# A change to a kernel

A Trainium2 kernel in raw Bass. Each change is traced through the code before it is run; then its result is given, and at the end why.

## The inputs

From the reference program:

~~~python
kernel_name = 'mk_conv_preact_d4_conv_nchw1024_r4_d78267'
~~~

The reference program's inputs, by name, type and shape:

~~~text
x: float32 [8, 256, 32, 32]
L0_conv_in_proj_w: float32 [768, 256]
L0_conv_in_proj_b: float32 [768]
L0_conv_dw_w: float32 [256, 1, 3]
L0_conv_dw_b: float32 [256]
L0_conv_dbc_w: float32 [34, 256]
L0_conv_dbc_b: float32 [34]
L0_conv_A_log: float32 [2, 8]
L0_conv_Dparam: float32 [2]
L0_conv_mobius: float32 [2, 4]
L0_conv_out_proj_w: float32 [256, 256]
L0_conv_out_proj_b: float32 [256]
L1_conv_gate_w: float32 [8, 256]
L1_conv_w1: float32 [8, 256, 256]
L1_conv_w2: float32 [8, 256, 256]
L1_conv_w3: float32 [8, 256, 256]
L2_conv_ow1: float32 [512, 256, 3, 3]
L2_conv_ob1: float32 [512]
L2_conv_w1: float32 [64, 256, 1, 1]
L2_conv_g1: float32 [64]
L2_conv_b1: float32 [64]
L2_conv_m1: float32 [64]
L2_conv_v1: float32 [64]
L2_conv_ow2: float32 [128, 64, 3, 3]
L2_conv_ob2: float32 [128]
L2_conv_w2: float32 [64, 64, 3, 3]
L2_conv_g2: float32 [64]
L2_conv_b2: float32 [64]
L2_conv_m2: float32 [64]
L2_conv_v2: float32 [64]
L2_conv_ow3: float32 [128, 64, 3, 3]
L2_conv_ob3: float32 [128]
L2_conv_w3: float32 [256, 64, 1, 1]
L2_conv_g3: float32 [256]
L2_conv_b3: float32 [256]
L2_conv_m3: float32 [256]
L2_conv_v3: float32 [256]
L3_conv_weights: float32 [256, 64]
~~~

## The kernel

This version passes the check below. Parts that the changes do not touch are left out, as marked.

~~~python
from contextlib import ExitStack
import concourse.bass as bass
from concourse import mybir
F32 = mybir.dt.float32
BF16 = mybir.dt.bfloat16
F32R = mybir.dt.float32r
ALU = mybir.AluOpType
ACT = mybir.ActivationFunctionType
AX = mybir.AxisListType.X
P = 128
B = 8
C = 256
KC = C // P
SIDE = 32
N = SIDE * SIDE
NT = N // P
HALF = 512
NH = N // HALF
PAD = SIDE + 2
HEADS = 2
S = 8
ROWS = 3 * S
DBC = 1 + 2 * S
E = 8
CM = 64
BLK = 32
NG = BLK // 4
UNITS = P // BLK
QUADS = P // (UNITS * 4)
CROWS = 80
IMGS = 4
EXPERT_IMGS = 4
LAST_IMGS = 4
PASS = 4
GN_EPS = 1e-5
BN_EPS = 1e-5
class Stage:
    def __init__(self, nc, ctx, tag):
        self.nc, self.ctx, self.tag, self.sems = nc, ctx, tag, {}
    def sb(self, name, shape, dt=F32):
        return self.ctx.enter_context(self.nc.sbuf_tensor(f"{self.tag}_{name}", shape, dt))
    def sem(self, name):
        if name not in self.sems:
            self.sems[name] = self.ctx.enter_context(self.nc.semaphore(f"{self.tag}_{name}"))
        return self.sems[name]
# ... lines 46 to 51 left out
        self.eng, self.sem, self.n = eng, sem, 0
# ... lines 53 to 64 left out
def norm_spread(nc, dve, st, link, moments, psum, m=0):
# ... lines 66 to 71 left out
def norm_end(nc, dve, st, moments, psum, m=0):
# ... lines 73 to 76 left out
def norm_stats_vector(nc, dve, st, link, x, stats, moments, psum, m=0):
# ... lines 78 to 80 left out
def norm_means_tensor(nc, pe, st, moments, average, psum, m=0):
# ... lines 82 to 84 left out
def norm_vars_tensor(nc, pe, st, moments, average, psum, m=0):
# ... lines 86 to 88 left out
def norm_stats_tensor(nc, pe, st, moments, average, psum, m=0):
    norm_means_tensor(nc, pe, st, moments, average, psum, m)
    norm_vars_tensor(nc, pe, st, moments, average, psum, m)
def norm_stats_pool(nc, pool, st, moments, minus_half, m=0):
# ... lines 93 to 104 left out
def build_scan_layer(nc, t, ps, xcur):
    with ExitStack() as ctx:
        st = Stage(nc, ctx, "l0")
        sem = st.sem
# ... lines 109 to 136 left out
            row = so.sb("row", [P, 2, HEADS, N])
# ... lines 138 to 274 left out
        rows = st.sb("rows", [P, NT, HEADS, ROWS])
# ... lines 276 to 287 left out
        seen = st.sb("seen", [P, 2, N])
        acc = st.sb("acc", [P, HEADS, N])
        silu_out, old_x, mixed, rest_y = dbx, acc, seen, dbx[:, 0, :]
        stored = [ctx.enter_context(nc.semaphore(f"l0_stored_{n}")) for n in ("even", "odd")]
# ... lines 292 to 300 left out
        def bank(g):
            return (6 + g % 2) * HALF
# ... lines 303 to 313 left out
        def scan_block(scan_b, prepare_b, norm_b, even):
            scan, prepare, norm = scan_b is not None, prepare_b is not None, norm_b is not None
            mine, other = (0, 1) if even else (1, 0)
            with nc.Block() as block:
# ... lines 318 to 353 left out
                def _(act):
                    def project(m, j):
# ... lines 356 to 358 left out
                        nc.scalar.activation(part, ps[:, bank(g):bank(g) + HALF], ACT.Silu,
                                             bias=in_b[:, m:m + 1]).then_inc(read(g), 1)
                        return g
                    def conv_silu(k):
                        act.wait_ge(sem("conv_ready"), k + 1)
                        nc.scalar.activation(xf[:, k, :], xf[:, k, :], ACT.Silu,
                                             bias=dw_b[:, k:k + 1]).then_inc(sem("xf_ready"), 1)
                    def turn(h, j):
# ... lines 367 to 421 left out
                    if scan:
# ... lines 423 to 427 left out
                        for j in range(NH):
                            for m in range(KC):
                                act.wait_ge(sem("out_projected"), j * KC + m + 1)
                                lo = m * N + j * HALF
                                nc.scalar.activation(silu_out[:, m, j * HALF:(j + 1) * HALF], ps[:, lo:lo + HALF], ACT.Silu,
                                                     bias=out_b[:, m:m + 1]).then_inc(sem("out_ready"), 1)
                @block.vector
                def _(dve):
                    link = Chain(dve, sem("dve_chain"))
                    tt, ts, stt = nc.vector.tensor_tensor, nc.vector.tensor_scalar, nc.vector.scalar_tensor_tensor
# ... lines 438 to 526 left out
                    if scan:
                        for h in range(HEADS):
                            if h:
                                skip_term(h)
                            for j in range(NH):
                                n = h * NH + j
                                dve.wait_ge(sem("y_high"), n + 1)
                                half = slice(j * HALF, (j + 1) * HALF)
# ... lines 535 to 540 left out
                    for h in range(HEADS if scan else 0):
                        for j in range(NH):
                            dve.wait_ge(sem("y_moved"), h * NH + j + 1)
                            lo = (4 + 2 * h + j) * HALF
                            half = slice(j * HALF, (j + 1) * HALF)
# ... lines 546 to 551 left out
                    if scan:
                        dve.wait_ge(sem("old_x_loaded"), 16)
                        for j in range(NH):
                            half = slice(j * HALF, (j + 1) * HALF)
# ... lines 556 to 560 left out
                def _(pe):
# ... lines 562 to 574 left out
                    def turn(h, j):
# ... lines 576 to 713 left out
def build_expert_layer(nc, t, ps, src, dst):
    with ExitStack() as ctx:
        st = Stage(nc, ctx, "l1")
        sem = st.sem
# ... lines 718 to 723 left out
        index = st.sb("index", [P, E])
        with ExitStack() as own:
# ... lines 726 to 733 left out
            with nc.Block() as block:
                @block.sync
                def _(sp):
# ... lines 737 to 739 left out
                    for to, of in loads:
                        sp.dma_start(to, of).then_inc(sem("loaded"), 16)
# ... lines 742 to 748 left out
                def _(dve):
                    for n, (i, k) in enumerate(pieces):
                        dve.wait_ge(sem("high_ready"), n + 1)
                        w = weights[i][0]
                        nc.vector.tensor_tensor(w[:, 1, k], staged[:, i, k], w[:, 0, k].bitcast(F32),
                                                ALU.subtract).then_inc(sem("low_ready"), 1)
# ... lines 755 to 780 left out
        bank = lambda i: ps[:, i * HALF:(i + 1) * HALF]
# ... lines 782 to 791 left out
        with nc.Fori(0, B // EXPERT_IMGS) as turn:
            b0 = turn * EXPERT_IMGS
            with nc.Block() as block:
                @block.sync
                def _(sp):
                    for m in range(EXPERT_IMGS + 1):
                        if m < EXPERT_IMGS:
                            if m >= 2:
                                sp.wait_ge(sem(f"stored{m - 2}"), 16)
                            sp.dma_start(x[:, m % 2], image(src, b0 + m)).then_inc(sem(f"x_loaded{m}"), 16)
                        if m:
                            sp.wait_ge(sem("new_x"), NH * KC * m)
                            sp.dma_start(image(dst, b0 + m - 1), x[:, (m - 1) % 2]).then_inc(sem(f"stored{m - 1}"), 16)
                    for m in range(max(0, EXPERT_IMGS - 2), EXPERT_IMGS):
                        sp.wait_ge(sem(f"stored{m}"), 16)
# ... lines 807 to 811 left out
                def _(act):
# ... lines 813 to 821 left out
                    for i, (m, j, e, f) in enumerate(steps):
                        for p in parts_at(i, ("exp", "copy0", "copy1")):
                            router(*p)
                        if f == 0:
# ... lines 826 to 828 left out
                            nc.scalar.activation(weight[:, (i // KC) % 2, :], bank(4), ACT.Copy).then_inc(sem("weight_ready"), 1)
# ... lines 830 to 832 left out
                        nc.scalar.activation(act1[:, i % 2, :], bank(i % 2), ACT.Gelu).then_inc(sem("gelu_ready"), 1)
                @block.vector
                def _(dve):
                    link = Chain(dve, sem("dve_chain"))
                    tt, ts, stt = nc.vector.tensor_tensor, nc.vector.tensor_scalar, nc.vector.scalar_tensor_tensor
                    def spread(v):
# ... lines 839 to 866 left out
                    def router(part, m):
# ... lines 868 to 878 left out
                        elif part == "shift":
# ... lines 880 to 882 left out
                            tt(prob[:, :, :], logits, spread(best[:, :, 0]), ALU.subtract).then_inc(sem("shifted"), 1)
# ... lines 884 to 886 left out
                    def new_x(k):
                        m, j, _, _ = steps[k]
                        dve.wait_ge(sem("down_done"), k + 1)
                        for c in range(KC):
                            part = x[:, m % 2, c, j * HALF:(j + 1) * HALF]
                            nc.vector.tensor_tensor(part, bank(5 + c), part, ALU.add).then_inc(sem("new_x"), 1)
# ... lines 893 to 910 left out
                def _(pe):
# ... lines 912 to 953 left out
                    def down(i):
# ... lines 955 to 964 left out
                    for i in range(len(steps)):
# ... lines 966 to 968 left out
                        if i >= 2:
                            down(i - 2)
                    down(len(steps) - 2)
                    down(len(steps) - 1)
            st.clear()
class Coordinates:
# ... lines 975 to 994 stand in the diff
        sem = st.sem
        ow = st.sb("ow", [P, 2, KC, 9, 2, C], F32R)
        ob = st.sb("ob", [P, 2 * KC])
        grid = st.sb("grid", [P, 2, N])
# ... lines 999 to 1001 left out
        with ExitStack() as own:
# ... lines 1003 to 1010 left out
            with nc.Block() as block:
# ... lines 1012 to 1024 left out
                def _(dve):
                    for i, (k, taps) in enumerate(pieces):
                        dve.wait_ge(sem("high_ready"), i + 1)
                        nc.vector.tensor_tensor(ow[:, 1, k, taps], staged[:, k, taps], ow[:, 0, k, taps].bitcast(F32),
                                                ALU.subtract).then_inc(sem("low_ready"), 1)
# ... lines 1030 to 1034 left out
                    pool.wait_ge(sem("const"), 2)
            st.clear()
        x = st.sb("x", [P, 2, KC, N])
# ... lines 1038 to 1043 stand in the diff
            b0 = turn * IMGS
            with nc.Block() as block:
                @block.sync
                def _(sp):
                    for m in range(2):
                        sp.dma_start(x[:, m], image(xcur, b0 + m)).then_inc(sem(f"x_loaded{m}"), 16)
                    for i, (m, k, y) in enumerate(kinds):
                        if k == 0 and y == 0:
                            sp.wait_ge(sem("steps_ready"), KC * (m + 1))
                            for kk in range(KC):
                                sp.dma_start(dense[bass.ds((b0 + m) * KC + kk, 1)].rearrange("a i p j -> (a p) i j"),
                                             x[:, m % 2, kk, :].rearrange("p (i j) -> p i j", j=SIDE))\
                                  .then_inc(sem(f"stored{m}"), 16)
                            if m + 2 < IMGS:
# ... lines 1058 to 1070 stand in the diff
                def _(pool):
                    link = Chain(pool, sem("pool_chain"))
                    for m in range(IMGS):
                        norm_stats_pool(nc, pool, st, moments, minus_half, m)
# ... lines 1075 to 1081 stand in the diff
                            nc.gpsimd.tensor_tensor(to[:, :, 1:SIDE], rows[:, :, 1:SIDE], rows[:, :, 0:SIDE - 1],
                                                    ALU.subtract).then_inc(sem("steps_ready"), 1)
                            pool.wait_ge(sem("steps_ready"), KC * m + k + 1)
                @block.vector
                def _(dve):
                    link = Chain(dve, sem("dve_chain"))
                    def norm(m):
                        dve.wait_ge(sem(f"x_loaded{m}"), 16)
                        xm = x[:, m % 2]
# ... lines 1091 to 1096 stand in the diff
                    norm(0)
# ... lines 1098 to 1107 stand in the diff
                            norm(m + 1)
                @block.tensor
                def _(pe):
                    norm_stats_tensor(nc, pe, st, moments, average, ps[:, 7 * HALF:8 * HALF], 0)
                    for i, (m, k, y) in enumerate(kinds):
                        if i >= 2:
                            pe.wait_ge(sem("coords_ready"), i - 1)
                        for j in range(NH):
# ... lines 1116 to 1119 left out
                            for n in range(KC * 9):
                                kk, tap = divmod(n, 9)
                                if k == 0 and y == 0 and j == 0 and tap == 0:
                                    pe.wait_ge(sem("split_ready"), KC * m + kk + 1)
                                for r, (a, c) in enumerate(PRODUCTS):
                                    ins = nc.tensor.matmul(ps[:, lo:lo + HALF], ow[:, a, kk, tap, y, k * P:(k + 1) * P],
                                                           padded_rows(pad[:, m, c, kk], j, tap), start=(n == 0 and r == 0),
# ... lines 1127 to 1172 stand in the diff
                    for r in range(4):
                        mine = slice(r * SIDE, (r + 1) * SIDE)
# ... lines 1175 to 1210 stand in the diff
                for r in range(2):
                    sp.wait_ge(sem(f"stored{r}"), 16 * sets)
            @block.scalar
            def _(act):
                def evacuate(r):
                    act.wait_ge(sem("folded"), QUADS * (r + 1))
# ... lines 1217 to 1264 stand in the diff
                                                   1.0, ps[:, lo:lo + 2 * HALF], ALU.min,
                                                   ALU.mult).then_inc(sem("weighted"), 1)
                for n in range(-2, Q):
                    if n >= 0:
# ... lines 1269 to 1302 stand in the diff
                    pe.wait_ge(sem("weighted"), 2 * (n + 1))
                    if g == 0 and n:
                        pe.wait_ge(sem("res_ready"), n // QUADS)
                    for r in range(4):
# ... lines 1307 to 1322 stand in the diff
    link(nc.vector.tensor_scalar(out[:, 2], cols[:, 3], BN_EPS, None, ALU.add))
    nc.vector.tensor_scalar(out[:, 2], out[:, 2], 1.0, None, ALU.mult).then_inc(sem("bn_var"), 1)
    dve.wait_ge(sem("bn_root"), count)
    link(nc.vector.tensor_tensor(out[:, 0], cols[:, 0], out[:, 3], ALU.mult))
    link(nc.vector.tensor_tensor(out[:, 1], cols[:, 2], out[:, 0], ALU.mult))
    link(nc.vector.tensor_tensor(out[:, 1], cols[:, 1], out[:, 1], ALU.subtract))
def stacked_taps():
    return [(dx, 0, P) for dx in range(3)] + [(dx, 2, CM) for dx in range(3)]
def stacked_conv(nc, operands, out, concurrent):
    for i, (dx, dy, rows) in enumerate(stacked_taps()):
        for j in range(NH):
            if rows == P or concurrent:
                base, lift = 0, 0
            else:
                base, lift = j * CM, j
            y0 = j * (HALF // SIDE) + dy - lift
            for r, (weights, stack) in enumerate(operands):
                ins = nc.tensor.matmul(out[j], weights[base:base + rows, i, :],
                                       stack[base:base + rows, y0:y0 + HALF // SIDE, dx:dx + SIDE],
                                       start=(i == 0 and r == 0), stop=(i == 5 and r == len(operands) - 1),
                                       skip_group_check=True)
    return ins
# ... lines 1345 to 1352 stand in the diff
    }
    for n in (2, 3):
        c[f"ow{n}"] = st.sb(f"ow{n}", [P, 2, 6, P], F32R)
        c[f"ob{n}"] = st.sb(f"ob{n}", [P, 1])
# ... lines 1357 to 1369 stand in the diff
            (c["grid"][0:CM, :], t["row_of"].partition_broadcast(CM)),
            (c["grid"][CM:P, :], t["col_of"].partition_broadcast(CM)),
            (c["wide"][:, :, :], t["wide"].rearrange("(k p) o -> p k o", p=P)),
        ]
        with nc.Block() as block:
# ... lines 1375 to 1388 left out
            def _(dve):
                link = Chain(dve, sem("dve_chain"))
                dve.wait_ge(sem("loaded"), 16 * len(loads))
                link(nc.vector.tensor_copy(c["spread"][:, :, :, :], spread_f[:, :, :, :]))
                for n in (2, 3):
                    link(split_pair(nc, link, c[f"ow{n}"][:, 0], c[f"ow{n}"][:, 1], ow_f[n][:, :, :]))
                for i, n in enumerate(norms):
                    batch_norm_setup(nc, dve, link, sem, cols[n], c[f"bn{n}"], i + 1)
        st.clear()
    return c
def build_middle(nc, ps, consts, gathered, dense, coords, whole, n):
    with ExitStack() as ctx:
        st = Stage(nc, ctx, f"o{n}")
        sem = st.sem
        w, ow, ob, bn = (consts[f"{name}{n}"] for name in ("w", "ow", "ob", "bn"))
        grid = consts["grid"]
        x = st.sb("x", [P, PASS, KC, N] if n == 2 else [P, PASS, PAD, PAD])
        stack = st.sb("stack", [P, PASS, PAD, PAD])
# ... lines 1407 to 1412 stand in the diff
                     buf[CM:P, :, PAD - 2, 1:PAD - 1])
            for part in parts:
                nc.vector.memset(part, 0.0).then_inc(sem("border"), 1)
        rows = HALF // SIDE
        with nc.Fori(0, B // PASS) as turn:
            b0 = turn * PASS
            with nc.Block() as block:
                @block.sync
                def _(sp):
                    for m in range(PASS):
# ... lines 1423 to 1426 left out
                        else:
                            src = gathered[bass.ds(b * CM, CM), :].rearrange("p (y w) -> p y w", w=SIDE)
                            for r in range(2):
                                sp.dma_start(x[r * CM:(r + 1) * CM, m, 1 - r:SIDE + 1 - r, 1:SIDE + 1], src)\
                                  .then_inc(sem(f"x_loaded{m}"), 16)
                    for m in range(PASS):
                        b = b0 + m
                        sp.wait_ge(sem("steps_ready"), m + 1)
                        part = slice(m % 2 * CM, (m % 2 + 1) * CM)
# ... lines 1436 to 1450 stand in the diff
                    link = Chain(pool, sem("pool_chain"))
                    link(nc.gpsimd.memset(down[:, :, 0], 0.0))
                    pool.wait_ge(sem("border"), 5 * (n - 1))
                    for m in range(PASS):
# ... lines 1455 to 1460 stand in the diff
                @block.scalar
                def _(act):
                    for m in range(PASS):
# ... lines 1464 to 1474 left out
                def _(dve):
                    link = Chain(dve, sem("dve_chain"))
                    for buf in (stack, x) if n == 3 else (stack,):
                        zero_border(buf)
                    def split(m):
                        dve.wait_ge(sem("h_ready"), 4 * (m + 1))
                        if m >= 2:
                            dve.wait_ge(sem("offsets_ready"), m - 1)
# ... lines 1483 to 1497 stand in the diff
                    def conv(m):
                        pe.wait_ge(sem(f"x_loaded{m}"), 16 if n == 2 else 32)
# ... lines 1500 to 1502 left out
                        halves = [ps[j * CM:(j + 1) * CM, lo:lo + HALF] for j in range(NH)]
# ... lines 1504 to 1511 left out
                    def offsets(m):
                        pe.wait_ge(sem("pair_ready"), m + 1)
                        if m >= 2:
                            pe.wait_ge(sem("coords_ready"), m - 1)
# ... lines 1516 to 1526 left out
def build_last(nc, ps, consts, xcur, gathered, out):
    with ExitStack() as ctx:
        st = Stage(nc, ctx, "l3")
        sem = st.sem
# ... lines 1531 to 1538 left out
        with nc.Fori(0, B // LAST_IMGS) as turn:
            b0 = turn * LAST_IMGS
            with nc.Block() as block:
                @block.sync
                def _(sp):
                    for i in range(LAST_IMGS):
                        sp.dma_start(h[:, i, :], gathered[bass.ds((b0 + i) * CM, CM), :]).then_inc(sem(f"h_loaded{i}"), 16)
                        sp.dma_start(x[:, i], image(xcur, b0 + i)).then_inc(sem(f"x_loaded{i}"), 16)
                    for i in range(LAST_IMGS):
                        sp.wait_ge(sem("new_x"), KC * (i + 1))
                        sp.dma_start(image(out, b0 + i), x[:, i]).then_inc(sem("stored"), 16)
                    sp.wait_ge(sem("stored"), 16 * LAST_IMGS)
# ... lines 1551 to 1562 left out
                def _(dve):
# ... lines 1564 to 1575 left out
                    def add_last(i, m):
                        dve.wait_ge(sem("last_ready"), KC * i + m + 1)
                        tt(x[:, i, m, :], ps[:, (m + 1) * N:(m + 2) * N], x[:, i, m, :], ALU.add).then_inc(sem("new_x"), 1)
# ... lines 1579 to 1631 left out
def kernel_program(nc, t, out):
    with ExitStack() as ctx:
        def dram(name, shape, dt=F32):
            return nc.dram_tensor(name, shape, dt, kind="Internal").ap()
        ps = ctx.enter_context(nc.psum_tensor("ps", [P, 8 * HALF], F32))
# ... lines 1637 to 1643 stand in the diff
        build_offsets_1(nc, t, ps, xcur, dense, coords, whole)
        with ExitStack() as kept:
            consts = load_constants(nc, Stage(nc, kept, "l2"), t)
            build_gather(nc, ps, consts, dense, coords, whole, gathered, B * C // P, "g1")
            build_middle(nc, ps, consts, gathered, dense, coords, whole, 2)
# ... lines 1649 to 1652 left out
def constants():
# ... lines 1654 to 1658 left out
    col = lambda v: np.ascontiguousarray(v.reshape(NT, P).T.astype(np.float32))
    gx, gy = lin[tok % SIDE], lin[tok // SIDE]
    p = np.arange(P)
    sel_rows = np.zeros((3 * ROWS, ROWS, P), np.float32)
    for q in range(ROWS):
        sel_rows[q::ROWS, q, :] = 1
# ... lines 1665 to 1687 stand in the diff
        "average": (p[None, :] // 8 == p[:, None] // 8).astype(np.float32) / 8,
        "ident": np.eye(P, dtype=np.float32),
# ... lines 1690 to 1738 left out
~~~

## The check

Each version is built for the chip and then run in the instruction-level simulator with its race detector on. The run must end, and the outputs must be finite and agree with the reference within bounds. A version can fail by a data race, a semaphore race, a deadlock, NaN or inf, wrong values, a read of memory that it has not written, or a refusal by the build. The simulator fills memory that was never written with NaN and refuses most reads of bytes that still belong to an earlier tile.

## Change 1, to the kernel above

~~~diff
--- before.py
+++ after.py
@@ -975,20 +975,26 @@
     def __init__(self, st, parts):
         self.pos = st.sb("pos", [parts, 2, N])
         self.parts2 = st.sb("parts2", [parts, 2, 2, N], F32R)
-    def vector(self, nc, link, i, off, bias, grid):
+    def vector(self, nc, link, i, off, bias, grid, columns):
         stt, ts = nc.vector.scalar_tensor_tensor, nc.vector.tensor_scalar
-        high, low = (self.parts2[:, i % 2, j, :] for j in range(2))
         pos = self.pos[:, i % 2, :]
         link(stt(pos, off, bias, grid, ALU.add, ALU.add))
-        link(ts(pos, pos, 0.0, float(SIDE - 1), ALU.max, ALU.min))
-        link(nc.vector.tensor_copy(high, pos))
-        return nc.vector.tensor_tensor(low, pos, high.bitcast(F32), ALU.subtract)
+        clipped = ts(pos, pos, 0.0, float(SIDE - 1), ALU.max, ALU.min)
+        if columns is None:
+            return clipped
+        link(clipped)
+        high, low = (self.parts2[columns, i % 2, j, :] for j in range(2))
+        link(nc.vector.tensor_copy(high, pos[columns]))
+        return nc.vector.tensor_tensor(low, pos[columns], high.bitcast(F32), ALU.subtract)
     def stored(self, rows, i):
         return self.parts2[rows, i % 2, :, :].bitcast(F32)
 def padded_rows(pad, j, tap):
     dy, dx = divmod(tap, 3)
     rows = HALF // SIDE
     return pad[:, j * rows + dy:j * rows + dy + rows, dx:dx + SIDE]
+def ramp_base(nc, link, out, rows):
+    link(nc.vector.tensor_reduce(out, rows[:, 0:SIDE - 1, :].rearrange("p y w -> p w y"), AX, ALU.add))
+    return nc.vector.scalar_tensor_tensor(out, rows[:, SIDE - 1, :], -float(SIDE - 2), out, ALU.mult, ALU.add)
 def build_offsets_1(nc, t, ps, xcur, dense, coords, whole):
     with ExitStack() as ctx:
         st = Stage(nc, ctx, "o1")
@@ -1038,6 +1044,7 @@
         stats = st.sb("stats", [P, KC, 6 * NH])
         moments = st.sb("moments", [P, KC, 8])
         down = st.sb("down", [P, N])
+        base = st.sb("base", [P, 2, KC, SIDE])
         co = Coordinates(st, P)
         kinds = [(m, k, y) for m in range(IMGS) for k in range(KC) for y in range(2)]
         with nc.Fori(0, B // IMGS) as turn:
@@ -1058,13 +1065,14 @@
                                 sp.wait_ge(sem(f"stored{m}"), 16 * KC)
                                 sp.dma_start(x[:, m % 2], image(xcur, b0 + m + 2)).then_inc(sem(f"x_loaded{m + 2}"), 16)
                         sp.wait_ge(sem("coords_ready"), i + 1)
-                        sp.dma_start(coords[bass.ds((b0 + m) * KC + k, 1), y, :, :, :].rearrange("a p s n -> (a p) s n"),
-                                     co.stored(slice(0, P), i)).then_inc(sem(f"coords_stored{i}"), 16)
-                        if y == 0:
+                        if y == 1:
+                            sp.dma_start(coords[bass.ds((b0 + m) * KC + k, 1), :, :, :].rearrange("a p s n -> (a p) s n"),
+                                         co.stored(slice(0, P), i)).then_inc(sem(f"coords_stored{i}"), 16)
+                        else:
                             sp.dma_start(whole[bass.ds((b0 + m) * KC + k, 1)].rearrange("a j p n -> (a p) j n"),
                                          co.pos[:, i % 2, :].rearrange("p (j n) -> p j n", j=NH)).then_inc(sem(f"coords_stored{i}"), 16)
                     for i, (m, k, y) in enumerate(kinds):
-                        sp.wait_ge(sem(f"coords_stored{i}"), 16 * (2 - y))
+                        sp.wait_ge(sem(f"coords_stored{i}"), 16)
                     for m in range(IMGS):
                         sp.wait_ge(sem(f"stored{m}"), 16 * KC)
                 @block.gpsimd
@@ -1075,7 +1083,7 @@
                         pool.wait_ge(sem("split_ready"), KC * (m + 1))
                         for k in range(KC):
                             xk = x[:, m % 2, k, :]
-                            link(nc.gpsimd.tensor_copy(down[:, 0:SIDE], xk[:, 0:SIDE]))
+                            link(nc.gpsimd.tensor_copy(down[:, 0:SIDE], base[:, m % 2, k, :]))
                             link(nc.gpsimd.tensor_tensor(down[:, SIDE:N], xk[:, SIDE:N], xk[:, 0:N - SIDE], ALU.subtract))
                             rows, to = (v.rearrange("p (y w) -> p y w", w=SIDE) for v in (down[:, :], xk))
                             link(nc.gpsimd.tensor_copy(to[:, :, 0], rows[:, :, 0]))
@@ -1091,6 +1099,7 @@
                         norm_stats_vector(nc, dve, st, link, xm, stats, moments, ps[:, 7 * HALF:8 * HALF], m)
                         for k in range(KC):
                             link(normalise(nc, xm[:, k, :], xm[:, k, :], moments, k))
+                            link(ramp_base(nc, link, base[:, m % 2, k, :], xm[:, k, :].rearrange("p (y w) -> p y w", w=SIDE)))
                             inner = [pad[:, m, i, k, 1:SIDE + 1, 1:SIDE + 1] for i in range(2)]
                             split_pair(nc, link, inner[0], inner[1], xm[:, k, :].rearrange("p (y w) -> p y w", w=SIDE))\
                                 .then_inc(sem("split_ready"), 1)
@@ -1098,10 +1107,11 @@
                     for i, (m, k, y) in enumerate(kinds):
                         dve.wait_ge(sem("offsets_ready"), i + 1)
                         if i >= 2:
-                            dve.wait_ge(sem(f"coords_stored{i - 2}"), 16 * (2 - y))
+                            dve.wait_ge(sem(f"coords_stored{i - 2}"), 16)
                         lo = (i % 2) * N
                         col = 2 * k + y
-                        co.vector(nc, link, i, ps[:, lo:lo + N], ob[:, col:col + 1], grid[:, y, :])\
+                        co.vector(nc, link, i, ps[:, lo:lo + N], ob[:, col:col + 1], grid[:, y, :],
+                                  slice(0, P) if y else None)\
                           .then_inc(sem("coords_ready"), 1)
                         dve.wait_ge(sem("coords_ready"), i + 1)
                         if k == 0 and y == 0 and m + 1 < IMGS:
@@ -1127,46 +1137,39 @@
                                                            stop=(n == KC * 9 - 1 and r == 2))
                         ins.then_inc(sem("offsets_ready"), 1)
             st.clear()
-def channel_of(h, c):
-    return h if c == 0 else 2 + 3 * h + c - 1
 def build_gather(nc, ps, consts, dense, coords, whole, gathered, sets, tag):
     with ExitStack() as ctx:
         st = Stage(nc, ctx, tag)
         sem = st.sem
-        spread, fold, index = (consts[name] for name in ("spread", "fold", "index"))
-        KB, VB, PB, SB = 3, 2, 2, 3
+        spread, fold, index, clamp = (consts[name] for name in ("spread", "fold", "index", "clamp"))
+        VB, PB, SB = 2, 2, 5
         coord = st.sb("coord", [CROWS, 2, 4, N], F32R)
-        img = st.sb("img", [P, 2, QUADS // 2, 8, SIDE])
-        kw = st.sb("kw", [P, KB, 4, HALF])
+        img = st.sb("img", [P, 2, QUADS, 4, SIDE])
+        rows = st.sb("rows", [P, SB, 4, HALF])
         vw = st.sb("vw", [P, VB, 4, HALF])
         prod = st.sb("prod", [P, PB, 4, HALF])
         res = st.sb("res", [P, 2, HALF])
-        rows = st.sb("rows", [P, SB, 3, HALF])
         quads = [(s, j, g) for s in range(sets) for j in range(NH) for g in range(QUADS)]
         Q, PER_SET = len(quads), NH * QUADS
         bank = lambda i: ps[:, i * HALF:(i + 1) * HALF]
         RING, FOLD_BANK, ROW_BANK = 3, 3, 4
-        ring, at = [], {}
-        def turn_tasks(n):
-            order = [("v", n + 1, 0), ("v", n + 1, 1), ("v", n + 1, 2), ("k", n + 2, 0), ("v", n + 1, 3)]
-            return [t for t in order if 0 <= t[1] < Q]
-        for n in range(-2, Q):
-            for task in turn_tasks(n):
-                at[task] = len(ring)
-                ring.append(task)
+        def send_row(eng, q, r, half):
+            s, j, g = quads[q]
+            lo = r * SIDE + 4 * g
+            eng.dma_start(rows[r * SIDE:(r + 1) * SIDE, q % SB].rearrange("p c n -> p (c n)"),
+                          whole[s, j, lo:lo + 4].rearrange("q n -> (q n)").partition_broadcast(SIDE))\
+               .then_inc(sem(f"{half}_rows_sent{q % SB}"), 16)
+        def await_rows(eng, q):
+            for half in ("even", "odd"):
+                eng.wait_ge(sem(f"{half}_rows_sent{q % SB}"), 32 * (q // SB + 1))
         with nc.Block() as block:
             @block.sync
             def _(sp):
-                def send_rows(q):
-                    s, j, g = quads[q]
+                def send_even(q):
                     if q >= SB:
-                        sp.wait_ge(sem("sent_relu"), q - SB + 1)
-                    t, h = divmod(g, 2)
-                    for r in (0, 2, 1, 3):
-                        lo = r * SIDE + 8 * t + channel_of(h, 1)
-                        sp.dma_start(rows[r * SIDE:(r + 1) * SIDE, q % SB].rearrange("p c n -> p (c n)"),
-                                     whole[s, j, lo:lo + 3].rearrange("q n -> (q n)").partition_broadcast(SIDE))\
-                          .then_inc(sem(f"rows_sent{q % SB}"), 16)
+                        sp.wait_ge(sem("rows_summed"), q - SB + 1)
+                    for r in range(2):
+                        send_row(sp, q, r, "even")
                 def load_image(s):
                     if s >= 2:
                         sp.wait_ge(sem("rows_summed"), PER_SET * (s - 1))
@@ -1175,36 +1178,30 @@
                         sp.dma_start(img[mine, s % 2].rearrange("p t q j -> p (t q j)"),
                                      dense[s, :, mine, :].rearrange("i q j -> i (q j)")).then_inc(sem(f"img_loaded{s % 2}"), 16)
                 def load_columns(s, r):
+                    if s >= 2:
+                        sp.wait_ge(sem("ring_filled"), 4 * PER_SET * (s - 1))
                     sp.dma_start(coord[16 * r:16 * (r + 1), s % 2].bitcast(F32),
-                                 coords[s, 1, r * SIDE:(r + 1) * SIDE].rearrange("(t q) s n -> (q s) t n", t=4))\
+                                 coords[s, r * SIDE:(r + 1) * SIDE].rearrange("(t q) s n -> (q s) t n", t=4))\
                       .then_inc(sem(f"coord_loaded{s % 2}"), 16)
-                def load_rows(s):
-                    for t in range(4):
-                        sp.dma_start(coord[CM:CROWS, s % 2, t].bitcast(F32),
-                                     coords[s, 0].rearrange("(r t q) s n -> t r q s n", r=4, t=4)[t, :, 0:2]
-                                     .rearrange("r q s n -> r (q s) n")).then_inc(sem(f"coord_loaded{s % 2}"), 16)
                 def store(r):
                     s, j = divmod(r, NH)
                     sp.wait_ge(sem("res_ready"), r + 1)
                     sp.dma_start(gathered[s * P:(s + 1) * P, j * HALF:(j + 1) * HALF],
                                  res[:, r % 2, :]).then_inc(sem(f"stored{r % 2}"), 16)
-                send_rows(0)
+                send_even(0)
                 for r in range(4):
                     load_columns(0, r)
-                load_rows(0)
                 load_image(0)
-                send_rows(1)
-                send_rows(2)
+                for q in range(1, SB):
+                    send_even(q)
                 for q in range(SB, Q):
-                    send_rows(q)
+                    send_even(q)
                     s, part = divmod(q, PER_SET)
                     if s + 1 < sets:
-                        if part == 7:
+                        if part == 8:
                             load_image(s + 1)
-                        if 8 <= part < 12:
-                            load_columns(s + 1, part - 8)
-                        if part == 12:
-                            load_rows(s + 1)
+                        if 9 <= part < 13:
+                            load_columns(s + 1, part - 9)
                     if q % QUADS == SB + 2 and q >= QUADS:
                         store(q // QUADS - 1)
                 store(sets * NH - 1)
@@ -1217,48 +1214,50 @@
                     if r >= 2:
                         act.wait_ge(sem(f"stored{r % 2}"), 16 * (r // 2))
                     nc.scalar.activation(res[:, r % 2, :], bank(FOLD_BANK), ACT.Copy).then_inc(sem("res_ready"), 1)
-                for n in range(-2, Q):
-                    for task in turn_tasks(n):
-                        kind, q, c = task
-                        a = at[task]
-                        act.wait_ge(sem("ring_filled"), a + 1)
-                        if kind == "k":
-                            to = kw[:, q % KB, c, :]
-                            if q >= KB:
-                                act.wait_ge(sem("rows_summed"), q - KB + 1)
-                        else:
-                            to = vw[:, q % VB, c, :]
-                            if q >= VB:
-                                act.wait_ge(sem("weighted"), 2 * (q - VB + 1))
-                        nc.scalar.activation(to, bank(a % RING), ACT.Relu, bias=index[:, 0:1]).then_inc(sem("ring_read"), 1)
+                for n in range(-1, Q):
+                    if n + 1 < Q:
+                        for r in range(4):
+                            act.wait_ge(sem("ring_filled"), 4 * (n + 1) + r + 1)
+                            if r == 0 and n + 1 >= VB:
+                                act.wait_ge(sem("weighted"), 2 * (n + 1 - VB) + 1)
+                            if r == 2 and n + 1 >= VB:
+                                act.wait_ge(sem("weighted"), 2 * (n + 1 - VB) + 2)
+                            nc.scalar.activation(vw[:, (n + 1) % VB, r, :], bank((4 * (n + 1) + r) % RING), ACT.Relu,
+                                                 bias=index[:, 0:1]).then_inc(sem("ring_read"), 1)
                     if n >= QUADS and n % QUADS == 0:
                         evacuate(n // QUADS - 1)
                 evacuate(sets * NH - 1)
             @block.gpsimd
             def _(pool):
+                def send_odd(q):
+                    if q >= SB:
+                        pool.wait_ge(sem("rows_summed"), q - SB + 1)
+                    for r in range(2, 4):
+                        send_row(pool, q, r, "odd")
+                nc.gpsimd.memset(coord[CM:CROWS, :, :, :].bitcast(F32), 0.0).then_inc(sem("coord_zero"), 1)
+                pool.wait_ge(sem("coord_zero"), 1)
+                for q in range(SB):
+                    send_odd(q)
                 for q in range(Q):
-                    for c in range(4):
-                        if c == 0:
-                            pool.wait_ge(sem("ring_read"), at["k", q, 0] + 1)
-                        else:
-                            pool.wait_ge(sem("sent_relu"), q + 1)
-                        part = kw[:, q % KB, c, :]
-                        nc.gpsimd.tensor_scalar(part, part, 1.0, 0.0, ALU.min, ALU.max).then_inc(sem("clamped"), 1)
+                    await_rows(pool, q)
+                    part = rows[:, q % SB, 0, :]
+                    nc.gpsimd.tensor_scalar(part, part, clamp[:, 0:1], clamp[:, 1:2], ALU.max,
+                                            ALU.min).then_inc(sem("first_clamped"), 1)
+                    if q + SB - 2 >= SB and q + SB - 2 < Q:
+                        send_odd(q + SB - 2)
             @block.vector
             def _(dve):
-                def relu(q):
-                    dve.wait_ge(sem(f"rows_sent{q % SB}"), 64 * (q // SB + 1))
-                    if q >= KB:
-                        dve.wait_ge(sem("rows_summed"), q - KB + 1)
-                    nc.vector.tensor_scalar(kw[:, q % KB, 1:4, :].rearrange("p c n -> p (c n)"),
-                                            rows[:, q % SB].rearrange("p c n -> p (c n)"), index[:, 0:1], 0.0, ALU.add,
-                                            ALU.max).then_inc(sem("sent_relu"), 1)
+                def clamp_rows(q):
+                    await_rows(dve, q)
+                    part = rows[:, q % SB, 1:4, :].rearrange("p c n -> p (c n)")
+                    nc.vector.tensor_scalar(part, part, clamp[:, 0:1], clamp[:, 1:2], ALU.max,
+                                            ALU.min).then_inc(sem("rest_clamped"), 1)
                 def weigh(n, half):
                     if half == 0:
                         dve.wait_ge(sem("rows_summed"), n + 1)
                         if n >= PB:
                             dve.wait_ge(sem("folded"), n - PB + 1)
-                    dve.wait_ge(sem("ring_read"), at["v", n, 2 * half + 1] + 1)
+                    dve.wait_ge(sem("ring_read"), 4 * n + 2 * half + 2)
                     lo = (ROW_BANK + 2 * half) * HALF
                     nc.vector.scalar_tensor_tensor(prod[:, n % PB, 2 * half:2 * half + 2, :].rearrange("p r n -> p (r n)"),
                                                    vw[:, n % VB, 2 * half:2 * half + 2, :].rearrange("p r n -> p (r n)"),
@@ -1269,34 +1268,34 @@
                         weigh(n, 0)
                         weigh(n, 1)
                     if n + 2 < Q:
-                        relu(n + 2)
+                        clamp_rows(n + 2)
             @block.tensor
             def _(pe):
-                def spread_step(task):
-                    kind, q, c = task
-                    a = at[task]
+                def spread_step(q, r):
+                    a = 4 * q + r
                     s, j, g = quads[q]
                     t, h = divmod(g, 2)
                     if a >= RING:
                         pe.wait_ge(sem("ring_read"), a - RING + 1)
-                    if j == 0 and g == 0:
-                        pe.wait_ge(sem(f"coord_loaded{s % 2}"), 128 * (s // 2 + 1))
-                    nc.tensor.matmul(bank(a % RING), spread[:, h, c if kind == "v" else 4, :],
+                    if j == 0 and g == 0 and r == 0:
+                        pe.wait_ge(sem(f"coord_loaded{s % 2}"), 64 * (s // 2 + 1))
+                    nc.tensor.matmul(bank(a % RING), spread[:, h, r, :],
                                      coord[:, s % 2, t, j * HALF:(j + 1) * HALF], start=True,
                                      stop=True).then_inc(sem("ring_filled"), 1)
                 def rows_step(n):
                     s, j, g = quads[n]
                     if j == 0 and g == 0:
                         pe.wait_ge(sem(f"img_loaded{s % 2}"), 64 * (s // 2 + 1))
-                    pe.wait_ge(sem("clamped"), 4 * (n + 1))
+                    pe.wait_ge(sem("first_clamped"), n + 1)
+                    pe.wait_ge(sem("rest_clamped"), n + 1)
                     if n:
                         pe.wait_ge(sem("weighted"), 2 * n)
                     for c in range(4):
                         for r in range(4):
                             mine = slice(r * SIDE, (r + 1) * SIDE)
                             lo = (ROW_BANK + r) * HALF
-                            ins = nc.tensor.matmul(ps[c * SIDE:(c + 1) * SIDE, lo:lo + HALF], img[mine, s % 2, g // 2, channel_of(g % 2, c), :],
-                                                   kw[mine, n % KB, c, :], start=True, stop=True)
+                            ins = nc.tensor.matmul(ps[c * SIDE:(c + 1) * SIDE, lo:lo + HALF], img[mine, s % 2, g, c, :],
+                                                   rows[mine, n % SB, c, :], start=True, stop=True)
                     ins.then_inc(sem("rows_summed"), 1)
                 def fold_step(n):
                     s, j, g = quads[n]
@@ -1307,16 +1306,17 @@
                         ins = nc.tensor.matmul(ps[r * SIDE:(r + 1) * SIDE, FOLD_BANK * HALF:(FOLD_BANK + 1) * HALF],
                                                fold[:, g, :], prod[:, n % PB, r, :], start=(g == 0), stop=(g == QUADS - 1))
                     ins.then_inc(sem("folded"), 1)
-                for n in range(-2, Q):
-                    tasks = turn_tasks(n)
+                pe.wait_ge(sem("coord_zero"), 1)
+                for n in range(-1, Q):
                     if n >= 0:
                         rows_step(n)
-                    for task in tasks[:3]:
-                        spread_step(task)
+                    if n + 1 < Q:
+                        for r in range(3):
+                            spread_step(n + 1, r)
                     if n >= 1:
                         fold_step(n - 1)
-                    for task in tasks[3:]:
-                        spread_step(task)
+                    if n + 1 < Q:
+                        spread_step(n + 1, 3)
                 fold_step(Q - 1)
         st.clear()
 def batch_norm_setup(nc, dve, link, sem, cols, out, count):
@@ -1345,8 +1345,8 @@
 def load_constants(nc, st, t):
     sem = st.sem
     c = {
-        "spread": st.sb("spread", [CROWS, 2, 5, P], F32R), "fold": st.sb("fold", [P, QUADS, BLK]),
-        "index": st.sb("index", [P, 1]),
+        "spread": st.sb("spread", [CROWS, 2, 4, P], F32R), "fold": st.sb("fold", [P, QUADS, BLK]),
+        "index": st.sb("index", [P, 1]), "clamp": st.sb("clamp", [P, 2]),
         "w2": st.sb("w2", [P, KC, CM]), "w3": st.sb("w3", [P, 6, CM]), "w4": st.sb("w4", [CM, C]),
         "grid": st.sb("grid", [P, N]), "wide": st.sb("wide", [P, KC, C]), "average": st.sb("average", [P, P]),
         "minus_half": st.sb("minus_half", [P, 4]), "bn4": st.sb("bn4", [P, 4, KC]),
@@ -1357,13 +1357,13 @@
         c[f"bn{n}"] = st.sb(f"bn{n}", [P, 4, 1])
     norms = (2, 3, 4)
     with ExitStack() as own:
-        spread_f = own.enter_context(nc.sbuf_tensor("spread_f", [CROWS, 2, 5, P], F32))
+        spread_f = own.enter_context(nc.sbuf_tensor("spread_f", [CROWS, 2, 4, P], F32))
         ow_f = {n: own.enter_context(nc.sbuf_tensor(f"ow_f{n}", [P, 6, P], F32)) for n in (2, 3)}
         cols = {n: own.enter_context(nc.sbuf_tensor(f"bn_cols{n}", [P, 4, c[f"bn{n}"].shape[2]], F32)) for n in norms}
         loads = [
             (spread_f[:, :, :, :], t["sel_spread"]), (cols[2][0:CM, :, 0], t["bn1"]), (cols[2][CM:P, :, 0], t["bn1"]),
             (cols[3][0:CM, :, 0], t["bn2"]), (cols[3][CM:P, :, 0], t["bn2"]), (cols[4][:, :, :], t["bn3"]),
-            (c["fold"][:, :, :], t["sel_fold"]), (c["index"][:, :], t["one_minus_index"]),
+            (c["fold"][:, :, :], t["sel_fold"]), (c["index"][:, :], t["one_minus_index"]), (c["clamp"][:, :], t["row_clamp"]),
             (c["w2"][:, :, :], t["w_2"].rearrange("(k p) c -> p k c", p=P)), (c["w3"][:, :, :], t["w_3"]),
             (c["w4"][:, :], t["w_4"]), (ow_f[2][:, :, :], t["ow2"]), (ow_f[3][:, :, :], t["ow3"]),
             (c["ob2"][:, :], t["ob2"]), (c["ob3"][:, :], t["ob3"]), (c["average"][:, :], t["average"]),
@@ -1407,6 +1407,7 @@
         pair = st.sb("pair", [P, 2, 2, PAD, PAD], F32R)
         down = st.sb("down", [CM, SIDE, SIDE + 1])
         step = st.sb("step", [CM, PASS, N])
+        base = st.sb("base", [CM, PASS, SIDE])
         co = Coordinates(st, P)
         def zero_border(buf):
             parts = (buf[:, :, :, 0], buf[:, :, :, PAD - 1], buf[0:CM, :, 0, 1:PAD - 1], buf[:, :, PAD - 1, 1:PAD - 1],
@@ -1436,15 +1437,14 @@
                         sp.dma_start(dense[bass.ds(turn * (PASS // 2) + m // 2, 1), :, part, :].rearrange("a i p j -> (a p) i j"),
                                      step[:, m, :].rearrange("p (i j) -> p i j", j=SIDE)).then_inc(sem("stored"), 16)
                         sp.wait_ge(sem("coords_ready"), m + 1)
-                        for y in range(2):
-                            half = slice(m % 2 * CM, (m % 2 + 1) * CM)
-                            sp.dma_start(coords[bass.ds(turn * (PASS // 2) + m // 2, 1), y, half, :, :]
-                                         .rearrange("a p s n -> (a p) s n"),
-                                         co.stored(slice(y * CM, (y + 1) * CM), m)).then_inc(sem(f"coords_stored{m}"), 16)
+                        half = slice(m % 2 * CM, (m % 2 + 1) * CM)
+                        sp.dma_start(coords[bass.ds(turn * (PASS // 2) + m // 2, 1), half, :, :]
+                                     .rearrange("a p s n -> (a p) s n"),
+                                     co.stored(slice(CM, P), m)).then_inc(sem(f"coords_stored{m}"), 16)
                         sp.dma_start(whole[bass.ds(turn * (PASS // 2) + m // 2, 1), :, half, :].rearrange("a j p n -> (a p) j n"),
                                      co.pos[0:CM, m % 2, :].rearrange("p (j n) -> p j n", j=NH)).then_inc(sem(f"coords_stored{m}"), 16)
                     for m in range(PASS):
-                        sp.wait_ge(sem(f"coords_stored{m}"), 48)
+                        sp.wait_ge(sem(f"coords_stored{m}"), 32)
                     sp.wait_ge(sem("stored"), 16 * PASS)
                 @block.gpsimd
                 def _(pool):
@@ -1455,6 +1455,8 @@
                         pool.wait_ge(sem("h_ready"), 4 * (m + 1))
                         link(nc.gpsimd.tensor_tensor(down[:, :, 1:SIDE + 1], stack[0:CM, m, 1:SIDE + 1, 1:SIDE + 1],
                                                      stack[0:CM, m, 0:SIDE, 1:SIDE + 1], ALU.subtract))
+                        pool.wait_ge(sem("base_ready"), m + 1)
+                        link(nc.gpsimd.tensor_copy(down[:, 0, 1:SIDE + 1], base[:, m, :]))
                         nc.gpsimd.tensor_tensor(step[:, m, :].rearrange("p (y w) -> p y w", w=SIDE), down[:, :, 1:SIDE + 1],
                                                 down[:, :, 0:SIDE], ALU.subtract).then_inc(sem("steps_ready"), 1)
                         pool.wait_ge(sem("steps_ready"), m + 1)
@@ -1483,15 +1485,17 @@
                         else:
                             dve.wait_ge(sem("border"), 5 * (n - 1))
                         split_pair(nc, link, pair[:, m % 2, 0], pair[:, m % 2, 1], stack[:, m]).then_inc(sem("pair_ready"), 1)
+                        ramp_base(nc, link, base[:, m, :], stack[0:CM, m, 1:SIDE + 1, 1:SIDE + 1]).then_inc(sem("base_ready"), 1)
                     split(0)
                     for m in range(PASS):
                         if m + 1 < PASS:
                             split(m + 1)
                         dve.wait_ge(sem("offsets_ready"), m + 1)
                         if m >= 2:
-                            dve.wait_ge(sem(f"coords_stored{m - 2}"), 48)
+                            dve.wait_ge(sem(f"coords_stored{m - 2}"), 32)
                         lo = (4 + 2 * (m % 2)) * HALF
-                        co.vector(nc, link, m, ps[:, lo:lo + N], ob[:, 0:1], grid[:, :]).then_inc(sem("coords_ready"), 1)
+                        co.vector(nc, link, m, ps[:, lo:lo + N], ob[:, 0:1], grid[:, :], slice(CM, P))\
+                          .then_inc(sem("coords_ready"), 1)
                         dve.wait_ge(sem("coords_ready"), m + 1)
                 @block.tensor
                 def _(pe):
@@ -1637,7 +1641,7 @@
         xcur = dram("xcur", (B, C, N))
         dense = dram("dense", (B * C // P, SIDE, P, SIDE))
         gathered = dram("gathered", (B * C, N))
-        coords = dram("coords", (B * C // P, 2, P, 2, N))
+        coords = dram("coords", (B * C // P, P, 2, N))
         whole = dram("whole", (B * C // P, NH, P, HALF))
         build_scan_layer(nc, t, ps, xcur)
         build_expert_layer(nc, t, ps, xcur, xcur)
@@ -1665,23 +1669,23 @@
     sel_experts = np.zeros((3 * E, E, P), np.float32)
     for e in range(E):
         sel_experts[e::E, e, :] = 1
-    cols = np.zeros((UNITS, 8, 2, 2, 5, P), np.float32)
-    rows = np.zeros((UNITS, 2, 2, 2, 5, P), np.float32)
+    cols = np.zeros((UNITS, 8, 2, 2, 4, P), np.float32)
     fold = np.zeros((P, QUADS, BLK), np.float32)
-    for h in range(2):
-        for q in range(4):
-            mine = slice(q * SIDE, (q + 1) * SIDE)
-            rows[q, h, :, h, 4, mine] = 1
-            for n in range(4):
-                cols[n, channel_of(h, q), :, h, n, mine] = 1
-            for t in range(QUADS // 2):
-                fold[mine, 2 * t + h, 8 * t + channel_of(h, q)] = 1
-    spread = np.concatenate([cols.reshape(CM, 2, 5, P), rows.reshape(16, 2, 5, P)])
+    for q in range(4):
+        mine = slice(q * SIDE, (q + 1) * SIDE)
+        for h in range(2):
+            for r in range(UNITS):
+                cols[r, 4 * h + q, :, h, r, mine] = 1
+        for g in range(QUADS):
+            fold[mine, g, 4 * g + q] = 1
+    spread = np.concatenate([cols.reshape(CM, 2, 4, P), np.zeros((CROWS - CM, 2, 4, P), np.float32)])
+    row = p % SIDE
+    clamp = np.stack([np.where(row > 0, row - 1, 1), np.where(row > 0, row, 1)], 1).astype(np.float32)
     return {
         "sel_experts": ones_bf16(sel_experts), "ident_bf16": ones_bf16(np.eye(P)),
         "index": np.arange(E, dtype=np.float32), "one_minus_index": (1 - p % SIDE).astype(np.float32).reshape(P, 1),
         "row_of": (tok // SIDE).astype(np.float32), "col_of": (tok % SIDE).astype(np.float32),
-        "sel_spread": spread, "sel_fold": fold,
+        "sel_spread": spread, "sel_fold": fold, "row_clamp": clamp,
         "grid_token": tok.astype(np.float32),
         "col_x": col(gx), "col_y": col(gy), "col_token": col(tok),
         "below": (p[None, :] < p[:, None]).astype(np.float32),
~~~

### Trace

1. Hunks in order.
- `Coordinates.vector` gains `columns`; the high/low split covers only those partitions, or none.
- `ramp_base` is new (DVE reduce, then scalar_tensor_tensor).
- offsets_1: new `base` [P,2,KC,SIDE]; `coords` sent only for y=1, `whole` only for y=0; `coords_stored{i}` target 16; Pool copies `base` into `down[:, 0:SIDE]`.
- build_gather: `kw` and the `at` tables go; `rows` becomes [P,5,4,HALF]; sends split over SP ("even") and Pool ("odd"); `first_clamped`, `rest_clamped`, `coord_zero` are new; coord rows 64..79 are zeroed.
- load_constants: spread is [.,2,4,P]; new `clamp`.
- build_middle: new `base`, `base_ready`; `coords_stored` target 32.
- `coords` DRAM loses its y dim; selectors change; `row_clamp` is added.

2. Does the arithmetic still interpolate? Formerly the row weight was clamp(y-i+1, 0, 1) against D_i = x_i - x_(i-1), with D_0 = x_0. Now the weight is clamp(y, i-1, i) for i>0, which is the old weight plus (i-1), and row 0 has bounds (1, 1), giving 1.
The surplus is the sum over i=1..31 of (i-1)D_i = 30·x_31 - (x_1+...+x_30). Row 0 must therefore hold x_0 + x_1 + ... + x_30 - 30·x_31. `rows[:, 0:SIDE - 1, :]` sums rows 0..30 and `-float(SIDE - 2)` is -30: exact match.
Cancellation: products reach about 31·|D| in fp32, roughly 1e-5 to 1e-4 of error. The column weight remains `1.0 ... ALU.min` of a relu, in [0,1], so it does not magnify this. Small.

3. Is `base` in offsets_1 written before its read? norm(m) runs `link(ramp_base(...))` before the split_pair that increments `split_ready`; Pool waits `split_ready` at KC*(m+1) and then copies. The reduce inside is itself linked, so its result is not read stale by the next DVE op (the Trainium skill says the DRAIN alone would not protect that).
Slot reuse: norm(2) writes base slot 0 after `x_loaded2`, which SP sends after stored0, which follows `steps_ready` 2, after Pool's last image-0 read. Pool overwrites xk only after `split_ready`, later than ramp_base's read.

4. coords/pos in offsets_1. i=0 (y=0): stt linked, clip returned, `coords_ready` becomes 1; pos slot 0 goes to `whole`. i=1: slot 1, split into parts2 slot 1, stored to coords. i=2 waits `coords_stored0` >= 16: one DMA, 16. i=15 waits `coords_stored13`, also one DMA. Since i%2 equals y, parts2 slot 0 is never written; is it read? `co.stored(slice(0, P), i)` sits under `if y == 1`. The destination slice [1,P,2,N] becomes [P,2,N], the shape of stored.

5. Middle. `slice(CM, P)`: parts2 and pos both start at 64, one quadrant, and `grid[CM:P]` is col_of, so columns are split. `whole` takes pos[0:CM], which is rows. Two DMAs per m give 32, matching both waits.
Pool at m waits `base_ready` m+1 and copies over `down[:, 0, 1:33]` after a linked subtract, so the two writes are ordered; the copy is linked before the step subtract. DVE increments base_ready once per split(m), without depending on Pool: no cycle. base has one slot per m. ramp_base reads `stack` after the `h_ready` wait.

6. rows slots in the gather. QUADS=8, PER_SET=16. Sends 0..4 go at the start; q=5 on SP waits `rows_summed` 1, when rows_step(0) has finished reading slot 0. Pool at q=2 sends 5 with the same wait; at q=Q-4 it sends Q-1, then stops. Each half gives 2·16=32 per use; `await_rows` wants 32*(q//SB+1) on both. Could a later send fill an earlier count? Send q+5 needs rows_summed q+1, which needs both clamps of q, which followed their waits. No.
Pool clamps channel 0 and DVE channels 1:4: disjoint. PE waits `first_clamped` and `rest_clamped` n+1 before reading `rows[mine, n % SB, c, :]`.

7. Can this lock? Pool at iteration q waits rows_summed q-1, meaning rows_step(q-2); that needs first_clamped q-1, and Pool has already issued q+1 clamps. It also needs weighted 2(q-2) and rest_clamped q-1. DVE starts with clamps 0 and 1, then weigh 0, clamp 2. weigh(0,0) needs rows_summed 1, which PE gives at n=0 once both clamps of 0 are done. DVE clamp q needs rows q, sent after rows_summed q-4, and DVE is then past weigh(q-2). Closed.
PE n=-1: spreads a=0..2, then a=3 waits ring_read 1. ACT q=0 reads in the same order. ACT q=2, r=0 waits weighted 1 and r=2 waits weighted 2, the halves of weigh(0) on that vw slot. `ring_read` 4n+2·half+2 is exactly the second relu of the half.
fold_step(7) is at PE n=8, before spread(9,3); ACT reaches evacuate(0) after that ring entry and waits folded 8. fold_step(8) at n=9 waits res_ready 1. SP store(0) at q=15 has already sent rows through 15. All reachable.

8. coord and img. load_columns(s+1) at parts 9..12 waits `ring_filled` 64·s, all spreads of set s-1; SP at part 9 has already seen rows_summed 16s+5, so it does not block. Four DMAs give 64, matching PE's wait. load_image at part 8 waits rows_summed 16s. Are partitions 64..79 defined? `memset(coord[CM:CROWS...` covers both slots and PE waits `coord_zero`; the selector is zero there too, so no NaN·0.

9. Layout. A coord partition is 16r+2q8+s with channel 8t+q8; cols[r, 4h+q, :, h, r] picks channel 8t+4h+q = 4g+q. send_row starts at 32r+4g with 4 channels; img[mine, slot, g, c] is channel 4g+c of unit r; PSUM partitions c·32 meet vw partitions q·32; fold puts channel 4g+q. Consistent. Row tiles r write separate banks 4..7.

10. Operands and space. The two pointer scalars `clamp[:, 0:1]`, `clamp[:, 1:2]` are both fp32 [P,1] in SBUF, satisfying the shared-dtype rule of the Trainium skill; the Pool operands are in SBUF, not PSUM. `clamp` is loaded in `loads`, and the count is `len(loads)`. Whether `t` picks up every key of constants() is on unprinted lines. Gather: kw frees 24576 bytes, rows grows 22528. The offsets_1 growth is 512 bytes; its printed large buffers, with pad taken at four images, come near 201 KB against about 212,800, so it fits if unprinted buffers are small.

11. Nothing found fails. The riskiest access is the in-place refill of `rows` from two queues; `rows_summed` at q-SB+1 on each sender together with the two `await_rows` counts closes it. The base-row identity in step 2 holds too. The remaining doubt is builder acceptance of the strided reduce and the Pool pointer scalars, and numerical margin. The forecast is a pass.

Verdict before the run: it passes the check (chance of passing: 87 in 100).

### Result

The version passed the check. It also gave the right result on a Trainium2 chip.

## Why change 1 passed

A near version failed with a data race:

~~~text
RaceCondition: Serialization hazard (Pool instruction with Q7 core 0 writing SBUF partitions 64-79 then Pool instruction with Q7 core 4 writing SBUF partitions 64-79): the earlier instruction is Pool instruction #250 and engine Pool is only synchronized with Pool instructions through #249 when the current instruction issues; two Q7 cores both reading, or both writing, the same 16 SBUF partitions at the same time can corrupt data and hang the Pool engine (seen on trn2 hardware). Make the Pool engine wait for the earlier instruction's completion before it issues the current one.
Earlier instruction:
[cut]
~~~

From that version to this one:

~~~diff
--- before.py
+++ after.py
@@ -1236,4 +1236,5 @@
                         send_row(pool, q, r, "odd")
                 nc.gpsimd.memset(coord[CM:CROWS, :, :, :].bitcast(F32), 0.0).then_inc(sem("coord_zero"), 1)
+                pool.wait_ge(sem("coord_zero"), 1)
                 for q in range(SB):
                     send_odd(q)
~~~

The easiest break was between two Pool instructions: `nc.gpsimd.memset(coord[CM:CROWS, :, :, :].bitcast(F32), 0.0)` and the first `nc.gpsimd.tensor_scalar(part, part, ...)`. Q7 cores are counted from the operand's start partition. The memset starts at CM = 64 and covers 16 partitions, so core 0 writes 64-79. The clamp starts at partition 0 and covers 128, so core 4 writes 64-79.

The tiles differ, but the partitions are the same. The message states the rule: two cores both writing the same 16 partitions at once can corrupt data and hang Pool. The Trainium skill's GPSIMD page says consecutive Pool instructions are no barrier between cores.

The line that holds is `pool.wait_ge(sem("coord_zero"), 1)` on Pool. The near version lacked only that line and failed with core 0, then core 4, on 64-79. Instruction #250 is likely the memset, and the later one likely the clamp for q = 0; the message's naming of them is cut. Nothing else there supplies the order: `send_odd` waits only for q >= SB, `await_rows` counts row DMAs, and the PE's own `coord_zero` wait does not hold Pool. Later clamps all start at partition 0, so core and partitions match again.

The trace in hindsight. The forecast was right. The trace nevertheless missed the likeliest break. Step 8 took up the memset only for whether partitions 64..79 are defined and closed on "PE waits `coord_zero`"; Pool's own wait, and the core shift between a start of 64 and a start of 0, were not examined. Step 11 ranked the refill of `rows` as riskiest; its counts do hold on recount: two sends of 16 per half, against 32*(q // SB + 1).

The pass settles the doubts of steps 10 and 11 about numerical margin, the strided reduce, Pool's pointer scalars and the key `row_clamp`. The space figure in step 10 rested on a guessed `pad` shape in left-out lines; the build accepted the real total.

To carry over. When a change adds a Pool instruction whose operand starts at a different partition from its Pool neighbours, count the Q7 cores from each start, and check that Pool itself waits for the earlier instruction wherever different cores reach the same 16 partitions, even in different tiles.
